# A change to a kernel

A Trainium2 kernel in raw Bass for eight cores. Each change is traced through the code before it is run; then its result is given, and at the end why.

## The inputs

From the reference program:

~~~python
kernel_name = 'mk_hybrid_d1_jaxref_1024_02ed6e'
~~~

The reference program's inputs, by name, type and shape, before any split over the cores:

~~~text
L0_attn_a_x: float32 [16, 2048, 1024]
L0_attn_a_Wq: float32 [1024, 1024]
L0_attn_a_bq: float32 [1024]
L0_attn_a_Wk: float32 [1024, 1024]
L0_attn_a_bk: float32 [1024]
L0_attn_a_Wv: float32 [1024, 1024]
L0_attn_a_bv: float32 [1024]
L0_attn_a_Wo: float32 [1024, 1024]
L0_attn_b_Wq: float32 [1024, 1024]
L0_attn_b_Wk: float32 [1024, 1024]
L0_attn_b_Wv: float32 [1024, 1024]
L0_attn_b_Wo: float32 [1024, 1024]
L0_attn_b_bo: float32 [1024]
L0_ffn_Wp1: float32 [1024, 128]
L0_ffn_bp1: float32 [128]
L0_ffn_Wp2: float32 [128, 8]
L0_ffn_bp2: float32 [8]
L0_ffn_W1: float32 [8, 1024, 2048]
L0_ffn_b1: float32 [8, 2048]
L0_ffn_W2: float32 [8, 2048, 1024]
L0_ffn_b2: float32 [8, 1024]
L0_ffn_Wo: float32 [1024, 1024]
L0_ffn_bo: float32 [1024]
~~~

## The kernel

This version passes the check below. Parts that the changes do not touch are left out, as marked.

~~~python
import numpy as np
from contextlib import ExitStack
import concourse.bass as bass
import concourse.mybir as mybir
from concourse.bass_utils import run_bass_kernel_spmd
from concourse.bass_core_rust import IndirectOffsetOnAxis
F32 = mybir.dt.float32
BF16 = mybir.dt.bfloat16
I32 = mybir.dt.int32
ALU = mybir.AluOpType
AX = mybir.AxisListType
AF = mybir.ActivationFunctionType
B, S, D = 16, 2048, 1024
H, HD = 16, 64
NSEQ = 2
NT = S // 128
NG = S // 512
NCH = D // 128
FF = 2048
NFC = FF // 128
# ... lines 21 to 101 left out
class Table:
# ... lines 103 to 109 left out
    def N(self, sem, key=None, by=1):
        self.n[sem] = self.n.get(sem, 0) + by
        if key is not None:
            self.at[sem, key] = self.n[sem]
        return by
    def V(self, sem, key):
        return self.at[sem, key] if self.known else self.at.get((sem, key), 1)
    def last(self, sem):
        return self.n[sem]
def emit(nc, T):
    N, V, last = T.N, T.V, T.last
# ... lines 121 to 124 left out
    wks = nc.dram_tensor("wks", [128, NCH, D], BF16, kind="Internal")
    dr = {}
    for name, shape in [
        ("aWqT", [D, D]), ("aWkT", [D, D]), ("aWvT", [D, D]), ("aWoT", [D, D]),
        ("abq_fm", [128, NCH]), ("abk_fm", [128, NCH]), ("abv", [1, D]),
# ... lines 130 to 133 left out
        ("fb1r", [NEXP * 128, NFC]), ("fb2r", [NEXP * 128, NCH]),
        ("fWo", [D, D]), ("fbo", [1, D]),
    ]:
        dr[name] = nc.dram_tensor(name, shape, F32, kind="ExternalInput")
    sm = {name: es.enter_context(nc.semaphore(name)) for name in SEMS}
# ... lines 139 to 147 left out
    ident = sb("ident", [128, 128], BF16)
    psw = sb("psw", [128, 128], BF16)
    one1 = sb("one1", [128, 1])
    mask2 = sb("mask2", [128, 2], BF16)
    rev8 = sb("rev8", [128, NEXP])
    grid = sb("grid", [128, NFC])
    lnk = sb("lnk", [128, 1])
    mhalf = sb("mhalf", [128, 2])
# ... lines 156 to 159 left out
    idxw2 = sb("idxw2", [128, NSEQ, NFC], I32)
    idxb = sb("idxb", [128, NSEQ], I32)
    b1f = sb("b1f", [128, NSEQ, NFC])
    b2f = sb("b2f", [128, NSEQ, NCH])
    area = place[0]
    def put(off, name, shape, dt=F32):
        place[0] = area + int(off * KB)
        return sb(name, shape, dt)
    w_v = put(0, "a_wv", [128, NCH, D], BF16)
    w_q = put(16, "a_wq", [128, NCH, D], BF16)
    w_o = put(32, "a_wo", [128, NCH, D], BF16)
    k_sb = put(48, "k_sb", [128, NCH, S], BF16)
    w_k = put(80, "a_wk", [128, NCH, D], BF16)
    v_sb = put(80, "v_sb", [128, NT, NCH, 192], BF16)
    ring5 = [put(128 + 8 * i, f"ring5_{i}", [128, NCH, 512], BF16) for i in range(5)]
    cos_t = put(168, "cos_t", [128, S], BF16)
    sin_t = put(172, "sin_t", [128, S], BF16)
# ... lines 177 to 180 left out
    bv_bc = put(188, "bv_bc", [128, D], BF16)
    raw = put(190, "raw", [128, 2, 512], BF16)
    rt1 = put(192, "rt1", [128, 2, 512], BF16)
    rt2 = put(194, "rt2", [128, 2, 512], BF16)
    a_xt = put(196, "a_xt", [128, 2, D])
    a_xn = put(204, "a_xn", [128, D], BF16)
# ... lines 187 to 193 stand in the diff
    tg1 = sb("t_g1", [128, 512])
    tsh = sb("t_sh", [128, 512])
    tcb = sb("t_cb", [128, 512])
    tcs = sb("t_cs", [128, 2, 512], BF16)
    sels = sb("t_sels", [128, 2, NG, 128], BF16)
    frow = sb("t_frow", [1, 128])
    fcol = sb("t_fcol", [128, 1])
    poff = sb("t_poff", [128, 1])
    class Layer:
        pass
    def layer(n, w1, w2, wo, h, xnT, rs, bo, xn, xt, more):
# ... lines 205 to 208 left out
        f.wo = put(wo, f"wof{n}", [128, NCH, D], BF16)
        f.h = put(h, f"h_sb{n}", [128, NFC, 512], BF16)
# ... lines 211 to 219 left out
    def router_place(tag, off, off_w):
        r = Layer()
        r.wp1 = put(off_w, f"wp1_{tag}", [128, NCH, NAV])
        r.ones = put(off, f"ones_{tag}", [128, 128])
# ... lines 224 to 236 left out
        r.base = sb(f"sbase_{tag}", [128, 3])
        return r
    R_ = {(1, 0): router_place("a", 180, 184), (1, 1): router_place("f1", 200, 196),
          (3, 0): router_place("b", 132, 128), (3, 1): router_place("f3", 200, 196)}
# ... lines 241 to 270 left out
    half = [wide[0][:, 0, :], wide[0][:, 1, :], wide[1][:, 0, :], wide[1][:, 1, :]] + [b[:] for b in bank]
# ... lines 272 to 286 left out
        tt = flip_at(s, ci)
        return ([t0, t0 + 1] if ci == 0 else []) + ([tt + 2] if tt is not None and tt + 2 < NT else [])
    def ln_buf(s, t):
        return t % 4 if s == 0 else 1 if t < 8 else 1 + t % 2
    def o_buf(s, t):
        return 0 if t < 12 else ((0, 2, 3, 0), (0, 1, 2, 3))[s][t - 12]
# ... lines 293 to 305 stand in the diff
        g.affine_select(out=p3[:, :, 1], in_=p3[:, :, 1], compare_op=ALU.not_equal,
# ... lines 307 to 337 stand in the diff
        i = place(key)
        g.wait_ge(sm["lns"], V("lns", key))
        g.tensor_scalar(rn[:, i, 0:1], mv[:, i, 1:2], EPS_LN, None, ALU.add).then_inc(sm["lnr"], N("lnr"))
        g.wait_ge(sm["lnr"], last("lnr"))
        g.tensor_tensor(rn[:, i, 0:1], rn[:, i, 0:1], mhalf[:, 0:1], ALU.pow).then_inc(sm["lnr"], N("lnr"))
        g.wait_ge(sm["lnr"], last("lnr"))
        g.tensor_scalar(rn[:, i, 1:2], mv[:, i, 0:1], rn[:, i, 0:1], -1.0, ALU.mult, ALU.mult
                        ).then_inc(sm["lnr"], N("lnr", key))
    def load_w(g, n, nm, dst, src):
        for hf in range(2):
            g.dma_start(dst[:, hf * 4:hf * 4 + 4, :],
# ... lines 349 to 365 stand in the diff
                for c in range(NCH):
# ... lines 367 to 375 stand in the diff
                pool_cos(g, "kev", (s, "q", 0, c), c, 0)
# ... lines 377 to 383 stand in the diff
                gather_w1(g, 1, 0, range(0, 4))
            for g_ in range(1, NG):
                for c in range(NCH):
                    pool_cos(g, "qev", (s, "q", g_, c), c, g_)
            if s == 0:
                for t in range(8):
                    pool_rstd(g, (n, 1, t))
            else:
                g.wait_ge(sm["qmm"], V("qmm", (s, "q", NG - 1, NCH - 1)))
                for k in range(4):
                    pool_rstd(g, (1, k))
                    gather_w1(g, 1, 0, range(4 + k, 5 + k))
                gather_w2(g, 1, 0, range(0, 8))
    def pool_cos(g, sem, key, c, g_):
# ... lines 398 to 401 left out
        g.tensor_tensor(rt1[:, c % 2, :], raw[:, c % 2, :], cos_t[:, g_ * 512:(g_ + 1) * 512], ALU.mult
# ... lines 403 to 409 left out
    def gather_w1(g, n, s, cs):
        for c in cs:
            g.indirect_dma_start(F_[n].w1[s][:, c, :], None, dr["fW1"][:],
                                 IndirectOffsetOnAxis(idxw1[:, s, c:c + 1], 0)
                                 ).then_inc(sm[f"g1{c}"], N(f"g1{c}", (n, s), 16))
            if c == NCH - 1:
                g.indirect_dma_start(b1f[:, s, :], None, dr["fb1r"][:], IndirectOffsetOnAxis(idxb[:, s:s + 1], 0)
                                     ).then_inc(sm["gb1"], N("gb1", (n, s), 16))
    def gather_w2(g, n, s, cs):
        for c in cs:
            if c >= 8:
                g.wait_ge(sm[f"g2{c % 8}"], V(f"g2{c % 8}", (n, s, c - 8)))
            g.indirect_dma_start(F_[n].w2[s][c // 8][:, c % 8, :], None, dr["fW2"][:],
                                 IndirectOffsetOnAxis(idxw2[:, s, c:c + 1], 0)
                                 ).then_inc(sm[f"g2{c % 8}"], N(f"g2{c % 8}", (n, s, c), 16))
            if c == NFC - 1:
                g.indirect_dma_start(b2f[:, s, :], None, dr["fb2r"][:], IndirectOffsetOnAxis(idxb[:, s:s + 1], 0)
                                     ).then_inc(sm["gb2"], N("gb2", (n, s), 16))
    def pool_router_ones(g, n, s):
        g.wait_ge(sm["rl3"], V("rl3", (n, s)))
        g.memset(R_[n, s].ones[:], 1.0).then_inc(sm["rpl"], N("rpl", (n, s, "ones")))
    def pool_router(g, n, s):
        r = R_[n, s]
        g.wait_ge(sm["rdv"], V("rdv", (n, s, "var")))
        g.tensor_tensor(r.var[:], r.var[:], mhalf[:, 0:1], ALU.pow).then_inc(sm["rpl"], N("rpl", (n, s, "rstd")))
    def pool_ffn(g, n):
        f = F_[n]
        if n == 1:
            g.wait_ge(sm["pv"], V("pv", (1, NG * NCH * NT - 1)))
            gather_w2(g, n, 0, range(8, NFC))
            g.wait_ge(sm["om"], V("om", (0, 1, NT - 1, 1)))
        g.wait_ge(sm["bo3"], V("bo3", n))
        load_w(g, n, "wo", f.wo, dr["fWo"])
        for G in range(2 * NG):
            if G == 1:
                pool_router_ones(g, n, 1)
            if G + 1 < 2 * NG:
                for tl in range(4):
                    pool_rstd(g, (n, (G + 1) * 4 + tl))
            elif n == 1:
                for j in range(2):
                    pool_rstd(g, (2, j))
            if G == NG - 1:
                g.wait_ge(sm["hm"], V("hm", (n, NG - 1, NFC - 1)))
# ... lines 454 to 465 left out
            if G == NG - 1:
                g.wait_ge(sm["gb2"], V("gb2", (n, 0)))
                gather_w2(g, n, 1, range(8, NFC))
# ... lines 469 to 472 left out
        if n == 1:
            g.wait_ge(sm["hm"], V("hm", (n, 2 * NG - 1, NFC - 1)))
            load_w(g, 2, "wv", x_v, dr["bWvT"])
            load_w(g, 2, "wo", x_o, dr["bWoT"])
    def pool_attn_b(g, n):
# ... lines 478 to 481 left out
        for j in range(nj):
# ... lines 483 to 496 left out
            g.tensor_tensor(qn_[:, j % 2, :].rearrange("p (h d) -> p h d", h=H),
                            eq[:, j % 2, :].rearrange("p (h d) -> p h d", h=H),
                            sm16[:, :, None].broadcast_to([128, H, HD]), ALU.mult
                            ).then_inc(sm["qn"], N("qn", (n, j)))
            if j + 2 < nj:
                pool_rstd(g, (n, j + 2))
            if extra(j + 1) is not None:
                pool_rstd(g, (3, extra(j + 1)))
# ... lines 505 to 511 left out
            elif 4 <= i < 8:
                gather_w2(g, 3, 0, range(2 * i - 8, 2 * i - 6))
            elif i == 8:
                g.wait_ge(sm["bq_"], V("bq_", (n, nj - 1, 1)))
                gather_w2(g, 3, 0, range(8, NFC))
# ... lines 517 to 523 left out
    def load_x(sy, n, key, sem, dst, s, t):
        sy.dma_start(dst, rows(dsrc(n, s), t)).then_inc(sm[sem], N(sem, key, 16))
    def store_x(sy, n, key, src, s, t):
        i = stores[0] % 4
        if stores[0] >= 4:
            sy.wait_ge(sm[f"sd{i}"], last(f"sd{i}"))
# ... lines 530 to 535 left out
    def all_stored(sy):
        for i in range(4):
            sy.wait_ge(sm[f"sd{i}"], last(f"sd{i}"))
    def load_kv(sy, s, t):
        b = ln_buf(s, t)
        load_x(sy, 0, (0, s, t), f"ld{b}", x_buf[b], s, t)
    def load_o(sy, s, t):
        b = o_buf(s, t)
        load_x(sy, 0, (0, "o", s, t), f"ld{b}", x_buf[b], s, t)
    def store_o(sy, s, t):
        sy.wait_ge(sm["res"], V("res", (0, s, t, 1)))
        store_x(sy, 0, (0, s, t), x_buf[o_buf(s, t)], s, t)
    def load_router(sy, n, s):
# ... lines 549 to 551 left out
        sy.dma_start(r.wp1[:], dr["fWp1"].rearrange("(c p) f -> p c f", p=128)
                     ).then_inc(sm["rl0"], N("rl0", (n, s), 16))
        sy.dma_start(r.bp1[:], dr["fbp1"][:]).then_inc(sm["rl1"], N("rl1", (n, s), 16))
        sy.dma_start(r.wp2[:], dr["fWp2"][:]).then_inc(sm["rl2"], N("rl2", (n, s), 16))
        sy.dma_start(r.bp2[:], dr["fbp2"][0:1, :].partition_broadcast(128)
                     ).then_inc(sm["rl3"], N("rl3", (n, s), 16))
    def sp_attn_a(sy, n):
        sy.dma_start(bq_c[:], dr["abq_fm"][:]).then_inc(sm["bq"], N("bq", n, 16))
        sy.dma_start(bk_c[:], dr["abk_fm"][:]).then_inc(sm["bk"], N("bk", n, 16))
        for t in range(NT):
# ... lines 562 to 571 stand in the diff
                    stored(sy, (0, s, t - 1))
                elif s == 0:
                    sy.wait_ge(sm["lna"], V("lna", (n, 0, 12)))
                load_o(sy, s, t)
                for r in (2 * (t - 8), 2 * (t - 8) + 1):
# ... lines 577 to 582 left out
                    elif t >= 8 and r < 4:
                        if r > 0:
                            sy.wait_ge(sm["lnv"], V("lnv", (1, r - 1)))
                        load_x(sy, 1, (1, "pre", r), "ldp", x_buf[1], 0, r)
                store_o(sy, s, t)
            if s == 0:
                sy.wait_ge(sm["wks"], V("wks", n))
                sy.wait_ge(sm["pv"], V("pv", (s, NG * NCH * NT - 1)))
                for hf in range(2):
                    sy.dma_start(w_k[:, hf * 4:hf * 4 + 4, :], wks[:, hf * 4:hf * 4 + 4, :]
# ... lines 593 to 628 left out
    def sp_ffn(sy, n):
# ... lines 630 to 635 left out
        sy.dma_start(f.bo[:], dr["fbo"][0:1, :].partition_broadcast(128)).then_inc(sm["bo3"], N("bo3", n, 16))
# ... lines 637 to 640 left out
        for k in range(nk):
# ... lines 642 to 646 left out
            if k == nk - 5 and n == 1:
                sy.wait_ge(sm["rdv"], V("rdv", (n, 1, "idx")))
                sy.dma_start(bbo_bc[:], dr["bbo"][0:1, :].partition_broadcast(128)).then_inc(sm["bo"], N("bo", 2, 16))
                sy.wait_ge(sm["hm"], V("hm", (n, 2 * NG - 1, NFC - 1)))
# ... lines 651 to 680 left out
    def pe_flip(t, src, bk, sem, key):
        for c in range(NCH):
            ins = t.transpose(flip(bk)[:, c, :], src[:, c * 128:(c + 1) * 128], ident[:])
        ins.then_inc(sm[sem], N(sem, key))
# ... lines 685 to 688 left out
    def pe_a_flip(t, n, s, tt):
        t.wait_ge(sm["lna"], V("lna", (n, s, tt)))
        if tt > 1 and ln_sem(s, tt - 2) == "lna":
            t.wait_ge(sm["tra"], V("tra", (n, s, tt - 2)))
# ... lines 693 to 699 stand in the diff
    def pe_router(t, n, s, step, bk):
        r = R_[n, s]
        if step == 0:
            t.wait_ge(sm["xl"], V("xl", (n, s)))
            t.wait_ge(sm["rpl"], V("rpl", (n, s, "ones")))
            ins = t.matmul(half[bk][:, 0:8], r.ones[:], r.xl[:], start=True, stop=True)
        elif step == 1:
            t.wait_ge(sm["rdv"], V("rdv", (n, s, "sq")))
            ins = t.matmul(half[bk][:, 8:16], r.ones[:], r.xq[:], start=True, stop=True)
        elif step == 2:
# ... lines 710 to 730 left out
    def pe_swap(t, s, kind, g_, c):
        key = (s, kind, g_, c)
        t.wait_ge(sm["kev"], V("kev", key))
        prev = before_chunk(key, 2)
        if prev and prev[1:3] in (("k", 0), ("k", 1), ("k", 2), ("k", 3), ("q", 0)):
# ... lines 736 to 748 stand in the diff
        return t.matmul(half[bk], slot_q(s, qg)[:, cc, tl * 128:(tl + 1) * 128],
                        w_o[:, cc, hf * 512:(hf + 1) * 512], start=(cc == 0), stop=(cc == NCH - 1))
    def pe_last_out(t, n, s, u):
# ... lines 752 to 759 left out
    def pe_v(t, n, s, i, after):
        g_, tl, hf = i // 8, i // 2 % 4, i % 2
        if after is not None:
            t.wait_ge(sm["vev"], V("vev", (s, after)))
        for cc in range(NCH):
            if s == 0 and i < 2 and cc % 4 == 0:
                t.wait_ge(sm[f"wv{cc // 4}"], V(f"wv{cc // 4}", n))
            ins = t.matmul(half[4 + hf], slot_x(s, g_)[:, cc, tl * 128:(tl + 1) * 128],
                           w_v[:, cc, hf * 512:(hf + 1) * 512], start=(cc == 0), stop=(cc == NCH - 1))
        ins.then_inc(sm["vmm"], N("vmm", (s, i)))
    def v_order(s):
        return list(range(NG * 8)) if s == 0 else [12, 13] + [i for i in range(NG * 8) if i not in (12, 13)]
    def pe_attn_a(t, n, s):
        vo = v_order(s)
# ... lines 774 to 780 stand in the diff
                pe_v(t, n, s, vo[hh], None)
            pe_early_flip(t, (n, 1, 7))
            t.wait_ge(sm["trd"], V("trd", (n, 1, 7)))
            for u in range(8):
                pe_last_out(t, n, 0, u)
        for g_ in range(NG):
            if ln_sem(s, g_ * 4 + 3) == "lna":
# ... lines 788 to 793 stand in the diff
                if tt is not None:
                    pe_a_flip(t, n, s, tt)
                if s == 1 and (g_, c) in ((1, 3), (2, 0), (2, 5), (3, 4)):
# ... lines 797 to 799 left out
        for c in range(NCH):
            pe_chunk(t, n, s, "q", 0, c, w_q, "wq")
# ... lines 802 to 823 left out
        def value_halves(i, rg):
            hp, kc = i // 16 % 8, i % 16
            if rg != turn[0]:
                t.wait_ge(sm["pvh"], last("pvh"))
            for hh in range(2):
# ... lines 829 to 831 left out
                ins = t.matmul(half[4 + hh], v_sb[r, kc, hp, hh * 64:hh * 64 + 128],
# ... lines 833 to 838 left out
        def values_whole(i):
            hp, kc = i // 16 % 8, i % 16
            for hh in range(2):
                ins = t.matmul(half[4 + hh], v_sb[:, kc, hp, hh * 64:hh * 64 + 128],
# ... lines 843 to 850 left out
        def query_half(qg, r, k):
# ... lines 852 to 854 left out
            if k == 8:
                t.wait_ge(sm["qmh"], last("qmh"))
            ins = t.matmul(half[6], w_q[rows2[rg], cc, r * 128:(r + 1) * 128], slot_x(s, qg + 1)[rows2[rg], cc, :],
# ... lines 858 to 862 left out
        def out_half(qg, r, k):
# ... lines 864 to 866 left out
            if k == 0:
                if qg == 1 and r == 0:
                    for hf in range(2):
                        t.wait_ge(sm[f"wo{hf}"], V(f"wo{hf}", n))
# ... lines 871 to 873 left out
            if k in (7, 15):
                t.wait_ge(sm["omh"], last("omh"))
            tl, hf = r // 2, r % 2
            ins = t.matmul(half[7], slot_q(s, qg - 1)[rows2[rg], cc, tl * 128:(tl + 1) * 128],
                           w_o[rows2[rg], cc, hf * 512:(hf + 1) * 512], start=(k == 0), stop=(k == 15))
# ... lines 879 to 898 left out
        t.wait_ge(sm["ones"], V("ones", s))
# ... lines 900 to 926 left out
    def pe_hidden(t, n, G, fc):
# ... lines 928 to 934 left out
        if fc > 1 or G > 0:
            t.wait_ge(sm["hev"], V("hev", (n, G, fc - 2) if fc > 1 else (n, G - 1, NFC - 2 + fc)))
# ... lines 937 to 942 left out
    def pe_ffn(t, n, done):
        f = F_[n]
        for G in range(2 * NG):
# ... lines 946 to 973 left out
            for u in range(8):
# ... lines 975 to 980 left out
                for jc in range(NCH):
                    if u == 0:
                        t.wait_ge(sm["rev"], V("rev", (n, G, jc)))
                        if G == 0 and jc % 4 == 0:
                            t.wait_ge(sm[f"wo{jc // 4}"], V(f"wo{jc // 4}", n))
# ... lines 986 to 993 left out
    def pe_attn_b(t, n):
# ... lines 995 to 1037 left out
        for j in range(nj + 1):
            p = j - 1
            if j < nj:
# ... lines 1041 to 1043 left out
                proj(j, x_q, "wq", 0, "bq_")
            if p >= 0:
                t.wait_ge(sm["qn"], V("qn", (n, p)))
                pe_flip(t, qn_[:, p % 2, :], 5, "qt", (n, p))
# ... lines 1048 to 1054 left out
            if j < nj:
                if j > 1:
                    t.wait_ge(sm["res"], V("res", (n, j - 2, 1)))
                proj(j, x_k, "wk", 6, "bk_")
# ... lines 1059 to 1065 left out
            if e is not None:
                t.wait_ge(sm["lna"], V("lna", (3, e)))
                pe_flip(t, b_xne[:], 5, "tr", (3, e))
            if 0 <= step < 4:
                pe_router(t, 3, 0, step, 5)
            if j < nj:
                t.wait_ge(sm["qsm"], V("qsm", (n, j, "sub")))
                proj(j, x_v, "wv", 0, "bv_")
# ... lines 1074 to 1083 left out
            elif 0 <= step < 4:
# ... lines 1085 to 1090 left out
            if p >= 0:
# ... lines 1092 to 1096 left out
                for hf in range(2):
                    for c in range(NCH):
                        if p == 0 and c % 4 == 0:
                            t.wait_ge(sm[f"wo{c // 4}"], V(f"wo{c // 4}", n))
                        ins = t.matmul(half[6 + hf], af[:, p % 2, c, :], x_o[:, c, hf * 512:(hf + 1) * 512],
# ... lines 1102 to 1123 stand in the diff
            step(v.tensor_single_scalar(tg1[:], tcb[:], float(lim), cmp))
            step(v.tensor_tensor(tq[:], tq[:], tg1[:], fix))
        step(v.scalar_tensor_tensor(ang[:], tq[:], -TWO_PI_HI, ang[:], ALU.mult, ALU.add))
        step(v.tensor_scalar_mul(tq[:], tq[:], -TWO_PI_LO))
        step(v.tensor_add(ang[:], ang[:], tq[:]))
        step(v.tensor_scalar(ang[:], ang[:], float(np.pi), float(-np.pi), ALU.min, ALU.max), "ang")
        v.wait_ge(sm["sin"], V("sin", "half"))
        step(v.tensor_mul(tcb[:], tsh[:], tsh[:]))
        step(v.tensor_scalar(tcs[:, 0, :], tcb[:], -2.0, 1.0, ALU.mult, ALU.add), "cos")
    def dve_stats(v, key, x, ld, ldkey):
# ... lines 1134 to 1138 left out
        v.wait_ge(sm["lns"], last("lns"))
        v.bn_aggr(mv[:, i, :], st6[:, i % 8, :, :]).then_inc(sm["lns"], N("lns", key))
    def dve_early(v, key, prev, ld, ldkey):
        dve_stats(v, key, x_buf[1], ld, ldkey)
        if prev:
            v.wait_ge(sm["tr"], V("tr", prev))
        v.wait_ge(sm["lnr"], V("lnr", key))
        i = place(key)
        v.tensor_scalar(a_xn[:], x_buf[1], rn[:, i, 0:1], rn[:, i, 1:2], ALU.mult, ALU.add
                        ).then_inc(sm["lnv"], N("lnv", key))
    def dve_early_out(v, key, dst):
        v.wait_ge(sm["tr"], V("tr", key))
        v.tensor_copy(dst, flip(6)).then_inc(sm["trd"], N("trd", key))
    def dve_kv_stats(v, s, t):
        b = ln_buf(s, t)
        dve_stats(v, (0, s, t), x_buf[b], f"ld{b}", (0, s, t))
    def dve_rotate(v, key, psem, bk, dst):
        s, kind, g_, c = key
        v.wait_ge(sm[psem], V(psem, key))
        v.tensor_tensor(rt2[:, c % 2, :], half[bk], sin_t[:, g_ * 512:(g_ + 1) * 512], ALU.mult
                        ).then_inc(sm["rope"], N("rope", (key, "t2")))
        v.wait_ge(sm["rope"], last("rope"))
        v.wait_ge(sm["pt1"], V("pt1", key))
        v.tensor_tensor(dst, rt1[:, c % 2, :], rt2[:, c % 2, :], ALU.add).then_inc(sm["rope"], N("rope", key))
    PAIRS = [i ^ 1 for i in range(32)]
    def dve_rotate_own(v, key, dst):
        s, kind, g_, c = key
        v.wait_ge(sm["qev"], V("qev", key))
        v.stream_shuffle(rt2[:, c % 2, :], raw[:, c % 2, :], PAIRS).then_inc(sm["shf"], N("shf", key))
        v.wait_ge(sm["shf"], last("shf"))
        v.tensor_tensor(rt2[:, c % 2, :], rt2[:, c % 2, :], sin_t[:, g_ * 512:(g_ + 1) * 512], ALU.mult
                        ).then_inc(sm["rope"], N("rope", (key, "t2")))
        v.wait_ge(sm["rope"], last("rope"))
        v.wait_ge(sm["pt1"], V("pt1", key))
        v.tensor_tensor(dst, rt1[:, c % 2, :], rt2[:, c % 2, :], ALU.add).then_inc(sm["rope"], N("rope", key))
    def dve_last_out(v, s, u):
        dve_residual(v, s, (NG - 1) * 8 + u, 6 + u % 2)
    def dve_residual(v, s, u, bk):
        tt, hf = u // 2, u % 2
# ... lines 1178 to 1181 left out
        x = x_buf[b][:, hf * 512:(hf + 1) * 512]
        v.tensor_tensor(x, x, half[bk], ALU.add).then_inc(sm["res"], N("res", (0, s, tt, hf)))
    def dve_v(v, n, s, i):
        tt, hf = i // 2, i % 2
        v.wait_ge(sm["vmm"], V("vmm", (s, i)))
        v.tensor_tensor(v_sb[:, tt, hf * 4:hf * 4 + 4, :].rearrange("p c (b d) -> p c b d", b=3)[:, :, 0:3:2, :],
                        half[4 + hf].rearrange("p (c b d) -> p c b d", c=4, b=2),
                        bv_bc[:, hf * 512:(hf + 1) * 512].rearrange("p (c b d) -> p c b d", c=4, b=2),
                        ALU.add).then_inc(sm["vev"], N("vev", (s, i)))
# ... lines 1191 to 1199 stand in the diff
            for i in vo[:2]:
                dve_v(v, n, s, i)
            for u in range(8):
                dve_last_out(v, 0, u)
        for g_ in range(NG):
            sl = slice(g_ * 512, (g_ + 1) * 512)
# ... lines 1206 to 1213 stand in the diff
        for c in range(NCH):
            dve_rotate(v, (s, "q", 0, c), "pmm", 2 + c % 2, slot_q(s, 0)[:, c, :])
        if s == 0:
            v.wait_ge(sm["bv"], V("bv", (n, s)))
            v.wait_ge(sm["wks"], V("wks", n))
# ... lines 1219 to 1226 left out
        def normalize(i):
            dst = slot_q(s, i // 8)[:, i % 8, :]
            v.wait_ge(sm["nev"], last("nev"))
            v.tensor_copy(pv_s[0:64, :], pv_x[64:128, 0, :])
            v.tensor_copy(pv_s[64:128, :], pv_x[0:64, 1, :]).then_inc(sm["nrm"], N("nrm"))
            v.wait_ge(sm["nrm"], last("nrm"))
            v.reciprocal(pv_s[:], pv_s[:]).then_inc(sm["nrm"], N("nrm"))
            v.wait_ge(sm["nrm"], last("nrm"))
            for hh in range(2):
                r = slice(hh * 64, hh * 64 + 64)
                ins = v.tensor_tensor(dst[r, :], pv_x[r, hh, :], pv_s[r, :], ALU.mult)
            ins.then_inc(sm["nrm"], N("nrm", (s, i)))
        def query(i):
# ... lines 1240 to 1245 left out
            v.tensor_scalar(raw[:, i % 2, :], half[6], bq_c[:, i % 8:i % 8 + 1], None, ALU.add
                            ).then_inc(sm["qev"], N("qev", key))
        for i in range(NG * NCH + 1):
# ... lines 1249 to 1266 left out
            elif qg == NG - 1 and r < 4:
                dve_early(v, (1, r), (1, r - 1) if r > 0 else (n, 1, NT - 1), "ldp", (1, "pre", r))
    def dve_router(v, n, s, part, bk):
        r = R_[n, s]
        def step(ins, key=None):
            ins.then_inc(sm["rdv"], N("rdv", key and (n, s, key)))
            v.wait_ge(sm["rdv"], last("rdv"))
        if part != 2:
            v.wait_ge(sm["rpe"], V("rpe", (n, s, part)))
        if part == 0:
# ... lines 1277 to 1280 left out
        elif part == 1:
            step(v.reduce_sum(r.var[:], half[bk][:, 8:16], axis=AX.X), "sum2")
            step(v.tensor_scalar(r.var[:], r.var[:], 1.0 / D, EPS_LN, ALU.mult, ALU.add), "var")
            v.wait_ge(sm["rpl"], V("rpl", (n, s, "rstd")))
            step(v.tensor_scalar(r.xl[:], r.xl[:], r.var[:], None, ALU.mult), "xl")
        elif part == 2:
            v.wait_ge(sm["rac"], V("rac", (n, s)))
            step(v.tensor_copy(r.gateb[:], r.gate[:].broadcast_to([128, 128])), "gcb")
        else:
# ... lines 1290 to 1295 left out
            step(v.tensor_scalar(r.sel[:], r.sel[:], -1.0, float(NEXP), ALU.mult, ALU.add))
            v.tensor_scalar_mul(r.base[:, 0:1], r.sel[:], float(D))
            v.tensor_scalar_mul(r.base[:, 1:2], r.sel[:], float(FF))
            step(v.tensor_scalar_mul(r.base[:, 2:3], r.sel[:], 128.0))
# ... lines 1300 to 1302 left out
    def dve_ffn(v, n):
        f = F_[n]
        def flip_out(k):
            v.wait_ge(sm["tr"], V("tr", (n, k)))
# ... lines 1307 to 1313 left out
        for G in range(2 * NG):
            for tl in range(4):
# ... lines 1316 to 1325 left out
                v.wait_ge(sm["prep"], last("prep"))
# ... lines 1327 to 1334 left out
            elif n == 1:
                for j in range(2):
                    dve_stats(v, (2, j), b_xt[:, b_slot(j), :], f"ld{b_slot(j)}", (2, j))
            for u in range(8):
# ... lines 1339 to 1342 left out
                v.scalar_tensor_tensor(x, half[4 + hf], 0.3, x, ALU.mult, ALU.add
                                       ).then_inc(sm["res"], N("res", (n, k, hf)))
    def dve_attn_b(v, n):
# ... lines 1346 to 1350 left out
        def residual(j):
            v.wait_ge(sm["padd"], V("padd", (n, j)))
            for hf in range(2):
                x = b_xt[:, b_slot(j), hf * 512:(hf + 1) * 512]
                v.wait_ge(sm["om"], V("om", (n, j, hf)))
                v.tensor_tensor(x, x, half[6 + hf], ALU.add).then_inc(sm["res"], N("res", (n, j, hf)))
        stored(v, (1, nj - 8))
        stored(v, (1, nj - 6))
        for j in range(nj + 2):
# ... lines 1360 to 1362 left out
            if 0 <= p < nj:
                if p % NT == 0:
                    v.memset(kk[:, 0, :], EPS_B / SCALE_B).then_inc(sm["ksd"], N("ksd"))
                v.wait_ge(sm["ksd"], last("ksd"))
                v.wait_ge(sm["ks"], V("ks", (n, p)))
                v.tensor_tensor(kk[:, 1, :], kk[:, 0, :], ks8[:, :, 0], ALU.add).then_inc(sm["ksd"], N("ksd"))
                v.wait_ge(sm["ksd"], last("ksd"))
                v.reciprocal(rk[:], kk[:]).then_inc(sm["ksd"], N("ksd"))
                v.wait_ge(sm["ksd"], last("ksd"))
                v.tensor_tensor(kk[:, 0, :], kk[:, 0, :], ks8[:, :, 1], ALU.add
                                ).then_inc(sm["ksd"], N("ksd", (n, p, "rd")))
                v.wait_ge(sm["qt"], V("qt", (n, p)))
                for b in range(2):
                    ins = v.tensor_tensor(qts[:, p % 2, :, b * 64:(b + 1) * 64], flip(5)[:, :, b * 64:(b + 1) * 64],
                                          rk[:, b, :][:, :, None].broadcast_to([128, NCH, 64]), ALU.mult)
                ins.then_inc(sm["qte"], N("qte", (n, p)))
            if j < nj:
                v.wait_ge(sm["bq_"], V("bq_", (n, j, 1)))
                v.reduce_max(mx16[:], qv, axis=AX.X).then_inc(sm["qsm"], N("qsm"))
                v.wait_ge(sm["qsm"], last("qsm"))
# ... lines 1383 to 1395 left out
                v.wait_ge(sm["qsm"], last("qsm"))
# ... lines 1397 to 1401 left out
                for hf in range(2):
                    sl = slice(hf * 512, (hf + 1) * 512)
                    ins = v.scalar_tensor_tensor(kp[:, j % 2, sl], kps[hf], 0.0, ek[:, sl], ALU.max, ALU.add)
# ... lines 1405 to 1411 left out
    def dve_program(v):
        for s in range(NSEQ):
            dve_attn_a(v, 0, s)
# ... lines 1415 to 1428 stand in the diff
        a.activation(dst, x, AF.Identity, bias=rn[:, i, 1:2], scale=rn[:, i, 0:1]
                     ).then_inc(sm["lna"], N("lna", key))
    def act_router(a, n, s, bk):
        r = R_[n, s]
        a.wait_ge(sm["rpe"], V("rpe", (n, s, 2)))
        a.wait_ge(sm["rl1"], V("rl1", (n, s)))
# ... lines 1435 to 1443 stand in the diff
                   ).then_inc(sm["tra"], N("tra", (n, s, tt)))
        def chunk(kind, g_, c, bias):
            key = (s, kind, g_, c)
# ... lines 1447 to 1449 left out
                psem = "pmm" if prev[1] == "k" or prev[2] == 0 else "shf"
                a.wait_ge(sm[psem], V(psem, prev))
                a.wait_ge(sm["pt1"], V("pt1", prev))
# ... lines 1453 to 1468 stand in the diff
                    if tt + 1 < NT:
                        tile(tt + 1)
# ... lines 1471 to 1485 left out
    def act_ffn(a, n, done):
        f = F_[n]
        def tile(k):
            if k > 5:
                a.wait_ge(sm["tr"], V("tr", (n, k - 2)))
            act_ln(a, (n, k), f.xt[:, k % 8, :], f.xn[:, k % 2, :])
        for G in range(2 * NG):
# ... lines 1493 to 1497 left out
            for fc in range(done if G == 0 else 0, NFC):
# ... lines 1499 to 1505 left out
            for jc in range(NCH):
# ... lines 1507 to 1515 left out
                elif G + 1 < 2 * NG:
# ... lines 1517 to 1520 left out
                elif n == 1 and jc in (3, 5):
                    act_b_ln(a, 2, jc // 2 - 1)
    def act_b_ln(a, n, j):
        if j > 1:
            a.wait_ge(sm["tr"], V("tr", (n, j - 2)))
        act_ln(a, (n, j), b_xt[:, b_slot(j), :], b_xn[:, j % 2, :])
    def act_attn_b(a, n):
        nj = NSEQ * NT
        att8 = half[4].rearrange("p (c t) -> p c t", c=NCH)
        def flip_out(j):
            a.wait_ge(sm["tr"], V("tr", (n, j)))
            if j > 1:
                a.wait_ge(sm["bv_"], V("bv_", (n, j - 2, 1)))
            a.copy(b_xnT[:, j % 2, :, :], flip(6 if j == 0 else 5)).then_inc(sm["tra"], N("tra", (n, j)))
        def context_out(j, b):
# ... lines 1536 to 1543 left out
            for hh in range(2):
                r = slice(hh * 64, hh * 64 + 64)
                ins = a.copy(cn[r, b, :, r], wide[1][r, :, :].rearrange("p a (c e) -> p (a c) e", c=4)[:, :, r])
            ins.then_inc(sm["cne"], N("cne", (n, j, b)))
        def attention_out(j, b):
# ... lines 1549 to 1553 left out
            a.copy(af[:, j % 2, :, b * 64:(b + 1) * 64], att8).then_inc(sm["aev"], N("aev", (n, j, b)))
        flip_out(0)
        for j in range(nj + 1):
# ... lines 1557 to 1565 left out
            if e is not None:
                a.wait_ge(sm["tr"], V("tr", (3, e)))
                a.copy(F_[3].xnT[0][:, :, e * 128:(e + 1) * 128], flip(5)).then_inc(sm["tra"], N("tra", (3, e)))
            if j - NT == 5:
                act_router(a, 3, 0, 5)
            if j < nj:
# ... lines 1572 to 1587 left out
                for hf in range(2):
                    a.wait_ge(sm["bv_"], V("bv_", (n, j, hf)))
                    a.copy(vb[:, j % 2, hf * 512:(hf + 1) * 512], half[hf]).then_inc(sm["vcp"], N("vcp", (n, j, hf)))
# ... lines 1591 to 1602 left out
            if e is not None:
                if e > 0:
                    a.wait_ge(sm["tr"], V("tr", (3, e - 1)))
# ... lines 1606 to 1667 left out
    for core in range(ncores):
        out[core * NSEQ:(core + 1) * NSEQ] = np.asarray(res.results[core]["yout"]).reshape(NSEQ, S, D)
    return out
~~~

## The check

Each version is built for the chip and then run in the instruction-level simulator with its race detector on. The run must end, and the outputs must be finite and agree with the reference within bounds. A version can fail by a data race, a semaphore race, a deadlock, NaN or inf, wrong values, a read of memory that it has not written, or a refusal by the build. The simulator fills memory that was never written with NaN and refuses most reads of bytes that still belong to an earlier tile. The race detector takes semaphore waits and drains, with what follows from them, as order. Queue order serves between TensorE's matmuls and transposes, except in the row-tile case below; on another engine it does not order a compute instruction's write after an earlier compute instruction's read, whatever the distance. It also counts as data races, when nothing orders them, two engines on one PSUM bank and 32-partition quadrant, reads included; two matmuls from different row tiles of one tiling mode into one bank and quadrant; and two Pool instructions in which different Q7 cores both read or both write the same 16 partitions, the cores being counted from each operand's start partition. A wait on an engine's compute instruction covers its earlier compute instructions. Most reads of SBUF or PSUM bytes last written under another tensor's name are refused, padding included.

## Change 1, to the kernel above

~~~diff
--- before.py
+++ after.py
@@ -187,7 +187,9 @@
     bq_c = put(206, "bq_c", [128, NCH])
     bk_c = sb("bk_c", [128, NCH])
     x_buf = [a_xt[:, 0, :], a_xt[:, 1, :], a_xe[:, 0, :], a_xe[:, 1, :]]
-    pos = put(48, "t_pos", [128, 512])
+    a_xn2 = put(184, "a_xn2", [128, D], BF16)
+    xn_of = [a_xn, a_xn2]
+    pos = put(100, "t_pos", [128, 512])
     ang = sb("t_ang", [128, 512])
     tq = sb("t_tq", [128, 512])
     tqi = sb("t_tqi", [128, 512], I32)
@@ -293,13 +295,36 @@
     def ln_sem(s, t):
         return "lnv" if s == 1 and t < 8 else "lna"
     def pool_init(g):
+        load_w(g, 0, "wk", w_k, dr["aWkT"])
         g.memset(ident[:], 0.0).then_inc(sm["const"], N("const"))
+        g.memset(mhalf[:], -0.5)
+        g.memset(one1[:], 1.0).then_inc(sm["const"], N("const"))
+        for b in range(NG):
+            g.wait_ge(sm["const"], last("const"))
+            g.memset(poff[32 * b:32 * b + 32, :], float(512 * b)).then_inc(sm["const"], N("const"))
+        g.wait_ge(sm["const"], last("const"))
+        f3 = frow[:].rearrange("p (b i) -> p b i", b=NG)
+        for i in range(32):
+            ins = g.memset(f3[:, :, i], float(np.float32(10000.0 ** (-i / 32.0))))
+        ins.then_inc(sm["const"], N("const"))
+        g.wait_ge(sm["const"], last("const"))
+        g.iota(pos[:], pattern=[[1, 512]], base=0, channel_multiplier=0, allow_small_or_imprecise_dtypes=True)
+        g.wait_ge(sm["const"], last("const"))
+        g.affine_select(out=ident[:], in_=ident[:], compare_op=ALU.not_equal, fill=1.0, base=0,
+                        pattern=[[-1, 128]], channel_multiplier=1).then_inc(sm["const"], N("const", "first"))
         g.memset(psw[:], 0.0).then_inc(sm["const"], N("const"))
         g.memset(mask2[:], 1.0).then_inc(sm["const"], N("const"))
         g.memset(sels[:], 0.0).then_inc(sm["const"], N("const"))
         g.wait_ge(sm["const"], last("const"))
-        g.affine_select(out=ident[:], in_=ident[:], compare_op=ALU.not_equal,
-                        fill=1.0, base=0, pattern=[[-1, 128]], channel_multiplier=1)
+        for b in range(NG):
+            for k in range(2):
+                for two in range(2):
+                    s4 = sels[:, k, b, :].rearrange("p (h i two) -> p h i two", h=2, two=2)[:, :, :, two]
+                    g.affine_select(out=s4, in_=s4, compare_op=ALU.not_equal,
+                                    fill=-1.0 if (k, two) == (1, 0) else 1.0, base=-32 * b,
+                                    pattern=[[0, 2], [-1, 32]], channel_multiplier=1)
+        for tt in range(4):
+            pool_rstd(g, (0, 0, tt))
         p3 = psw[:].rearrange("p (i two) -> p i two", two=2)
         g.affine_select(out=p3[:, :, 0], in_=p3[:, :, 0], compare_op=ALU.not_equal,
                         fill=1.0, base=-1, pattern=[[-2, 64]], channel_multiplier=1)
@@ -307,31 +332,11 @@
                         fill=1.0, base=0, pattern=[[-2, 64]], channel_multiplier=1)
         g.affine_select(out=mask2[:, 0:1], in_=mask2[:, 0:1], compare_op=ALU.is_ge,
                         fill=0.0, base=63, pattern=[[0, 1]], channel_multiplier=-1)
-        for b in range(NG):
-            for k in range(2):
-                for two in range(2):
-                    s4 = sels[:, k, b, :].rearrange("p (h i two) -> p h i two", h=2, two=2)[:, :, :, two]
-                    g.affine_select(out=s4, in_=s4, compare_op=ALU.not_equal,
-                                    fill=-1.0 if (k, two) == (1, 0) else 1.0, base=-32 * b,
-                                    pattern=[[0, 2], [-1, 32]], channel_multiplier=1)
-        g.memset(v_sb[:, 6:, :, 64:128], 1.0)
-        g.memset(one1[:], 1.0)
-        g.memset(mhalf[:], -0.5)
         g.memset(lnk[:], float(-np.log(SCALE_B)))
-        g.iota(pos[:], pattern=[[1, 512]], base=0, channel_multiplier=0, allow_small_or_imprecise_dtypes=True)
         g.iota(rev8[:], pattern=[[-1, NEXP]], base=NEXP, channel_multiplier=0,
                allow_small_or_imprecise_dtypes=True)
-        ins = g.iota(grid[:], pattern=[[128, NFC]], base=0, channel_multiplier=1,
-               allow_small_or_imprecise_dtypes=True)
-        ins.then_inc(sm["const"], N("const"))
-        for b in range(NG):
-            g.wait_ge(sm["const"], last("const"))
-            g.memset(poff[32 * b:32 * b + 32, :], float(512 * b)).then_inc(sm["const"], N("const"))
-        g.wait_ge(sm["const"], last("const"))
-        f3 = frow[:].rearrange("p (b i) -> p b i", b=NG)
-        for i in range(32):
-            ins = g.memset(f3[:, :, i], float(np.float32(10000.0 ** (-i / 32.0))))
-        ins.then_inc(sm["const"], N("const", "all"))
+        g.iota(grid[:], pattern=[[128, NFC]], base=0, channel_multiplier=1,
+               allow_small_or_imprecise_dtypes=True).then_inc(sm["const"], N("const", "all"))
     def place(key):
         return 8 + key[1] if key[0] == 3 and key[1] < 4 else key[-1] % 8
     def pool_rstd(g, key):
@@ -349,17 +354,12 @@
                         src.rearrange("(c p) j -> p c j", p=128)[:, hf * 4:hf * 4 + 4, :]
                         ).then_inc(sm[f"{nm}{hf}"], N(f"{nm}{hf}", n, 16))
     def pool_attn_a(g, n):
-        load_w(g, n, "wk", w_k, dr["aWkT"])
-        load_w(g, n, "wq", w_q, dr["aWqT"])
-        load_w(g, n, "wv", w_v, dr["aWvT"])
-        load_w(g, n, "wo", w_o, dr["aWoT"])
         for s in range(NSEQ):
             if s > 0:
                 g.wait_ge(sm["nrm"], V("nrm", (s - 1, NG * NCH - 1)))
-            g.dma_start(bv_bc[:], dr["abv"][0:1, :].partition_broadcast(128)).then_inc(sm["bv"], N("bv", (n, s), 16))
-            if s == 0:
-                for tt in range(4):
-                    pool_rstd(g, (n, s, tt))
+            if s > 0:
+                g.dma_start(bv_bc[:], dr["abv"][0:1, :].partition_broadcast(128)
+                            ).then_inc(sm["bv"], N("bv", (n, s), 16))
             for g_ in range(NG):
                 if s == 1 and g_ == 1:
                     pool_router_ones(g, 1, 0)
@@ -367,9 +367,20 @@
                     tiles = stats_at(s, g_ * 8 + c)
                     if (g_, c) == (0, 0):
                         pool_rstd(g, (n, s, tiles.pop(0)))
+                    if s == 0 and c == 0:
+                        g.wait_ge(sm["sin"], V("sin", 2 * g_))
                     pool_cos(g, "kev", (s, "k", g_, c), c, g_)
                     for tt in tiles:
                         pool_rstd(g, (n, s, tt))
+                    if s == 0 and c == 7:
+                        if g_ == 0:
+                            load_w(g, n, "wq", w_q, dr["aWqT"])
+                        elif g_ == 1:
+                            load_w(g, n, "wv", w_v, dr["aWvT"])
+                            g.dma_start(bv_bc[:], dr["abv"][0:1, :].partition_broadcast(128)
+                                        ).then_inc(sm["bv"], N("bv", (n, s), 16))
+                        elif g_ == 2:
+                            load_w(g, n, "wo", w_o, dr["aWoT"])
                 if s == 1 and g_ == 1:
                     pool_router(g, 1, 0)
             for c in range(NCH):
@@ -377,7 +388,7 @@
             g.wait_ge(sm["pmm"], V("pmm", (s, "k", NG - 1, NCH - 1)))
             if s == 0:
                 g.wait_ge(sm["wks"], V("wks", n))
-            g.memset(v_sb[:, 0:6, :, 64:128], 1.0).then_inc(sm["ones"], N("ones", s))
+            g.memset(v_sb[:, 0:6 if s else NT, :, 64:128], 1.0).then_inc(sm["ones"], N("ones", s))
             if s == 1:
                 g.wait_ge(sm["rdv"], V("rdv", (1, 0, "idx")))
                 g.wait_ge(sm["vmm"], V("vmm", (s, NG * 8 - 1)))
@@ -562,10 +573,9 @@
             if t > 3:
                 sy.wait_ge(sm["lna"], V("lna", (n, 0, t - 4)))
             load_kv(sy, 0, t)
-            if t == 8:
-                for hf in range(2):
-                    sy.wait_ge(sm[f"wk{hf}"], V(f"wk{hf}", n))
-                sy.dma_start(wks[:], w_k[:]).then_inc(sm["wks"], N("wks", n, 16))
+        for hf in range(2):
+            sy.wait_ge(sm[f"wk{hf}"], V(f"wk{hf}", n))
+        sy.dma_start(wks[:], w_k[:]).then_inc(sm["wks"], N("wks", n, 16))
         for s in range(NSEQ):
             for t in range(12):
                 if t > 0:
@@ -693,7 +703,7 @@
         elif s > 0:
             t.wait_ge(sm["res"], V("res", (n, 0, NT - 1, tt % 2)))
             t.wait_ge(sm["trd"], V("trd", (n, s, 7)))
-        pe_flip(t, a_xn[:], 6 + tt % 2, "tr", (n, s, tt))
+        pe_flip(t, xn_of[tt % 2][:], 6 + tt % 2, "tr", (n, s, tt))
     def pe_early_flip(t, sem_key):
         t.wait_ge(sm["lnv"], V("lnv", sem_key))
         pe_flip(t, a_xn[:], 6, "tr", sem_key)
@@ -736,13 +746,15 @@
             t.wait_ge(sm["rope"], V("rope", (prev, "t2")))
         t.matmul(half[2 + c % 2], psw[:], raw[:, c % 2, :], start=True, stop=True
                  ).then_inc(sm["pmm"], N("pmm", key))
-    def pe_tables(t):
-        t.wait_ge(sm["tab"], V("tab", "cos"))
-        t.wait_ge(sm["sin"], V("sin", "sin"))
-        for i in range(2 * NG):
-            if i > 1:
+    def pe_tables(t, b):
+        if b == 0:
+            t.wait_ge(sm["const"], V("const", "all"))
+            t.wait_ge(sm["tab"], V("tab", "cos"))
+            t.wait_ge(sm["sin"], V("sin", "sin"))
+        for i in (2 * b, 2 * b + 1):
+            if b > 0:
                 t.wait_ge(sm["sin"], V("sin", i - 2))
-            t.matmul(half[4 + i % 2], sels[:, i % 2, i // 2, :], tcs[:, i % 2, :], start=True, stop=True
+            t.matmul(half[4 + i % 2], sels[:, i % 2, b, :], tcs[:, i % 2, :], start=True, stop=True
                      ).then_inc(sm["frq"], N("frq", i))
     def pe_out_mm(t, s, qg, u, cc, bk):
         tl, hf = u // 2, u % 2
@@ -774,7 +786,6 @@
         if s == 0:
             for tt in range(4):
                 pe_a_flip(t, n, s, tt)
-            pe_tables(t)
         else:
             for hh in range(2):
                 t.wait_ge(sm["nev"], V("nev", (0, NG * NCH - 1, hh)))
@@ -788,6 +799,8 @@
                 t.wait_ge(sm["tra"], V("tra", (n, s, g_ * 4 + 3)))
             for c in range(NCH):
                 pe_chunk(t, n, s, "k", g_, c, w_k, "wr" if s else "wk")
+                if s == 0 and g_ == 0 and c % 2 == 0:
+                    pe_tables(t, c // 2)
                 if (g_, c) != (0, 0):
                     pe_swap(t, *before_chunk((s, "k", g_, c), 1))
                 tt = flip_at(s, g_ * 8 + c)
@@ -1102,22 +1115,24 @@
                                        start=(c == 0), stop=(c == NCH - 1))
                     ins.then_inc(sm["om"], N("om", (n, p, hf)))
     def pe_program(t):
-        t.wait_ge(sm["const"], V("const", "all"))
+        t.wait_ge(sm["const"], V("const", "first"))
         t.matmul(half[0][:, 0:1], frow[:], one1[0:1, :], start=True, stop=True).then_inc(sm["frq"], N("frq", "col"))
         for s in range(NSEQ):
             pe_attn_a(t, 0, s)
         pe_ffn(t, 1, 0)
         pe_attn_b(t, 2)
         pe_ffn(t, 3, 6)
-    def dve_tables(v):
+    def dve_tables(v, part):
         def step(ins, key=None):
             ins.then_inc(sm["tab"], N("tab", key))
             v.wait_ge(sm["tab"], last("tab"))
-        v.wait_ge(sm["frq"], V("frq", "col"))
-        step(v.tensor_copy(fcol[:], half[0][:, 0:1]))
-        step(v.tensor_scalar(ang[:], pos[:], poff[:], fcol[:], ALU.add, ALU.mult))
-        step(v.tensor_scalar(tq[:], ang[:], float(1.0 / (2 * np.pi)), 0.5, ALU.mult, ALU.add))
-        step(v.tensor_copy(tqi[:], tq[:]))
+        if part == 0:
+            v.wait_ge(sm["frq"], V("frq", "col"))
+            step(v.tensor_copy(fcol[:], half[0][:, 0:1]), "col")
+            step(v.tensor_scalar(ang[:], pos[:], poff[:], fcol[:], ALU.add, ALU.mult))
+            step(v.tensor_scalar(tq[:], ang[:], float(1.0 / (2 * np.pi)), 0.5, ALU.mult, ALU.add))
+            step(v.tensor_copy(tqi[:], tq[:]))
+            return
         step(v.tensor_copy(tq[:], tqi[:]))
         step(v.scalar_tensor_tensor(tcb[:], tq[:], -TWO_PI_HI, ang[:], ALU.mult, ALU.add))
         for lim, cmp, fix in ((np.pi, ALU.is_gt, ALU.add), (-np.pi, ALU.is_lt, ALU.subtract)):
@@ -1191,9 +1206,10 @@
     def dve_attn_a(v, n, s):
         vo = v_order(s)
         if s == 0:
+            dve_tables(v, 0)
             for tt in range(4):
                 dve_kv_stats(v, s, tt)
-            dve_tables(v)
+            dve_tables(v, 1)
         else:
             dve_early_out(v, (n, 1, 7), slot_x(1, 1)[:, :, 3 * 128:4 * 128])
             v.wait_ge(sm["bv"], V("bv", (n, s)))
@@ -1206,8 +1222,8 @@
             for c in range(NCH):
                 for tt in stats_at(s, g_ * 8 + c):
                     dve_kv_stats(v, s, tt)
-                if s == 0 and g_ == 0 and c == 0:
-                    v.wait_ge(sm["sin"], V("sin", 2 * NG - 1))
+                if s == 0 and c == 0:
+                    v.wait_ge(sm["sin"], V("sin", 2 * g_ + 1))
                 dve_rotate(v, (s, "k", g_, c), "pmm", 2 + c % 2, k_sb[:, c, sl])
                 if s == 1 and (g_, c) in ((1, 2), (1, 7), (2, 4), (3, 3)):
                     dve_router(v, 1, 0, ((1, 2), (1, 7), (2, 4), (3, 3)).index((g_, c)), 4)
@@ -1415,14 +1431,15 @@
         dve_ffn(v, 1)
         dve_attn_b(v, 2)
         dve_ffn(v, 3)
-    def act_tables(a):
+    def act_sines(a):
         a.wait_ge(sm["tab"], V("tab", "ang"))
         a.activation(tsh[:], ang[:], AF.Sin, scale=0.5).then_inc(sm["sin"], N("sin", "half"))
         a.activation(tcs[:, 1, :], ang[:], AF.Sin).then_inc(sm["sin"], N("sin", "sin"))
-        for i in range(2 * NG):
-            b, dst = i // 2, (cos_t, sin_t)[i % 2]
+    def act_tables(a, b):
+        for i in (2 * b, 2 * b + 1):
             a.wait_ge(sm["frq"], V("frq", i))
-            a.copy(dst[:, b * 512:(b + 1) * 512], half[4 + i % 2]).then_inc(sm["sin"], N("sin", i))
+            a.copy((cos_t, sin_t)[i % 2][:, b * 512:(b + 1) * 512], half[4 + i % 2]
+                   ).then_inc(sm["sin"], N("sin", i))
     def act_ln(a, key, x, dst):
         i = place(key)
         a.wait_ge(sm["lnr"], V("lnr", key))
@@ -1435,9 +1452,9 @@
         a.activation(r.gate[:], half[bk][:, 16:17], AF.Gelu, bias=r.bp1[:]).then_inc(sm["rac"], N("rac", (n, s)))
     def act_attn_a(a, n, s):
         def tile(tt):
-            if tt > 0:
-                a.wait_ge(sm["tr"], V("tr", (n, s, tt - 1)))
-            act_ln(a, (n, s, tt), x_buf[ln_buf(s, tt)], a_xn[:])
+            if tt > 1 and (s, tt) != (1, 9):
+                a.wait_ge(sm["tr"], V("tr", (n, s, 7 if s == 1 and tt == 8 else tt - 2)))
+            act_ln(a, (n, s, tt), x_buf[ln_buf(s, tt)], xn_of[tt % 2][:])
         def flip_out(tt):
             a.wait_ge(sm["tr"], V("tr", (n, s, tt)))
             a.copy(slot_x(s, tt // 4)[:, :, tt % 4 * 128:(tt % 4 + 1) * 128], flip(6 + tt % 2)
@@ -1453,16 +1470,20 @@
             a.activation(raw[:, c % 2, :], half[c % 2], AF.Identity, bias=bias[:, c:c + 1]
                          ).then_inc(sm["kev"], N("kev", key))
         if s == 0:
+            tile(0)
             for tt in range(4):
-                tile(tt)
+                if tt < 3:
+                    tile(tt + 1)
                 flip_out(tt)
-            act_tables(a)
+            act_sines(a)
             a.wait_ge(sm["bk"], V("bk", n))
             a.wait_ge(sm["bq"], V("bq", n))
         tile(8 if s else 4)
         for g_ in range(NG):
             for c in range(NCH):
                 chunk("k", g_, c, bk_c)
+                if s == 0 and g_ == 0 and c % 2 == 0:
+                    act_tables(a, c // 2)
                 tt = flip_at(s, g_ * 8 + c)
                 if tt is not None:
                     flip_out(tt)
~~~

### Trace

1. The hunks in order.
 - Placement: adds `a_xn2` at offset 184 (1024 bf16, 2 KiB, 184 to 186) and `xn_of`. Moves `pos` and the table scratch behind it from 48 to 100.
 - `pool_init`: starts the `w_k` load, reorders memsets, iotas and selects, adds const key "first", moves in the four `pool_rstd`, drops the `v_sb[:, 6:]` ones.
 - `pool_attn_a`: spreads the wq, wv, wo and bv loads over g_ = 0, 1, 2. Adds a `sin` wait. The ones memset covers all NT tiles for s = 0.
 - `sp_attn_a`: the `wks` copy moves after the load loop.
 - PE: flips read `xn_of[tt % 2]`. `pe_tables(t, b)` is split over chunks 0, 2, 4, 6. The start waits for "first".
 - DVE: `dve_tables` is split in two parts. The `sin` wait becomes one per g_.
 - ACT: `act_sines` and `act_tables(a, b)`. `tile` waits for `tr` of tt-2 and writes `xn_of[tt % 2]`.

2. Table scratch at 100. `pos`, `ang`, `tq`, `tqi`, `tg1`, `tsh`, `tcb`, `tcs` and `sels` take 2 KiB each, so they end at 118, plus `frow` (512 B) and small columns. `w_k` ends at 96, so the early load misses them. `v_sb` spans 80 to 128 and covers them. Can the ones memset hit live tables? It follows `g.wait_ge(sm["pmm"], V("pmm", (s, "k", NG - 1, NCH - 1)))`. PE reaches that matmul after `pe_tables(3)`, whose group waited on "cos" and "sin". Closed. For s = 1 only tiles 0 to 5 are refilled. The reloaded `w_k` ends at 96, which is 16/3 tiles, so tiles 6 up keep the s = 0 ones. Closed.

3. `pool_init`. Is `ident` zeroed before its select? Several `wait_ge(const, last)` lie between. `poff[32 * b:...]` has a wait before each b and one after the loop, so the core-to-partition shift is ordered. `sels`, `psw` and `mask2` are zeroed or set, then waited on. `mhalf` is earlier than counted const increments that Pool waits on, so `pool_rstd` may read it. `frow`, `one1`, `pos` and `poff` precede "first", which PE waits for before the column matmul. DVE waits for `frq` "col". `psw` and `sels` are covered by the "all" wait in `pe_tables(0)`, after chunk (0,0) and before the first swap. Closed.

4. Is there a cycle in the start-up? Pool passes "first", then `pool_rstd` waits for DVE statistics. DVE runs part 0, needing only PE's column matmul behind "first", then statistics of x tiles. Pool goes on to "all". PE meets "all" only after the four flips and chunk (0,0). ACT runs four tiles, `act_sines` (needs "ang" from part 1), tile 4, then chunk (0,0) and `act_tables(0)`. Pool's `pool_cos` at (0,0) waits for `sin` 0. ACT sets it before chunk 2, which is the first to need `pt1` of chunk 0. No cycle on the printed lines.

5. PSUM. `half[0]` is read into `fcol` by DVE and then overwritten by chunk (0,0). PE waits before that chunk for `tra` of tile 3, which descends from DVE statistics issued after `step(..., "col")` had waited. Ordered. `half[4]` and `half[5]`: for b > 0 PE waits `sin` i-2 before reuse. Closed.

6. Tables per group. `cos_t` and `sin_t` group g_ is gated by `sin` 2*g_ on Pool and 2*g_+1 on DVE, each at c = 0. At g_ = 0 that is 0 and 1, at g_ = 3 it is 6 and 7. All are issued within g_ = 0. Closed.

7. `a_xn` as a pair. s = 0: tile 0 and 1 write with no wait, tile 2 waits for `tr` of 0, tile 15 for `tr` of 13. s = 1: tile 8 waits for `tr` of 7, the early flip that read `a_xn`. Tile 9 skips the wait because `a_xn2` was last flipped in s = 0. Between the two buffers themselves this is sound.

8. Who else owns 184 to 186? `bv_bc` begins at 188 and `sin_t` ends at 176. The tiles in lines 177 to 180 are left out, so nothing is claimed of them. But `R_ = {(1, 0): router_place("a", 180, 184)` is printed, and `r.wp1 = put(off_w, f"wp1_{tag}", [128, NCH, NAV])` puts `wp1_a` at offset 184 in F32. Its bytes per partition are 8 * NAV * 4, so it starts on the first byte of `a_xn2`. The overlap in address is certain.

9. Is `wp1_a` live while `a_xn2` is in use? `load_router(1, 0)` writes it: `sy.dma_start(r.wp1[:], ...).then_inc(sm["rl0"], ...)`. At s = 1, g_ = 1 Pool calls `pool_router_ones(g, 1, 0)`, which waits for `rl3`, the last DMA of the same function. So the `wp1` DMA is issued before any `pool_cos` of g_ = 1. The reader is router step 2, at (2,5) in `(g_, c) in ((1, 3), (2, 0), (2, 5), (3, 4))`. The bytes must therefore hold `wp1` from before (1,0) until (2,5).

10. When does `a_xn2` get written in s = 1? `tile(8)` opens the pass into `a_xn`. The rest follow `flip_out(tt)` one by one, so odd tiles 9, 11, 13 and 15 write `xn_of[1]`, which is `a_xn2`. `flip_at` is left out. The flips are spread over K chunks: tiles 8 to 11 must be flipped before group 2 and 12 to 15 before group 3, which allows 24 chunks for eight flips. To finish before the `wp1` load, all of them would have to lie inside the eight chunks of g_ = 0. With any wider spread, tile 13 or 15 is written after the load.

11. Does anything order the two? ACT's `tile` waits for `tr` and, in `act_ln`, for `lnr`. Neither names `rl0`. `pool_router_ones` waits for `rl3` only, and the Trainium skill states that DMAs through one engine are not ordered. So the ACT write of an odd tile whose `lnr` comes before that `rl3` wait, and PE's flip read of it in `a_xn2`, likely stand unordered against the `wp1` DMA. Lines 549 to 551 and 593 to 628 may hold waits before the load, which could order it after an earlier ACT write, but they cannot order a later one behind the DMA.

12. If the schedule happens to order DMA then ACT, the step 2 matmul reads `wp1` bytes last written under `a_xn2`, which is refused. The unordered write pair is met earlier than that read.

13. Remaining places. `wks` moves after load 15, whose wait is `lna` of 11. `v_sb` writers wait for `wks`, so `w_k` is saved first. The wq, wv and wo loads are issued before PE needs them. `bv` keeps its keys (n, 0) and (n, 1). These close.

14. Ranking: the collision of `a_xn2` with the `wp1_a` DMA at offset 184 in the second sequence comes first. The refused read at router step 2 is its follow-on. The doubt left is the hidden flip schedule. The forecast is a data race between the router weight load and ACT's write, or PE's read, of `a_xn2`.

Verdict before the run: it fails with a data race (chance of passing: 17 in 100).

### Result

The version failed with a data race.

~~~text
RaceCondition: Single-core race (core 0)
WRITE(a_xn2_84) without proper synchronization with prior op WRITE(wp1_a_127) that updates rl0 to 16, but this WRITE only waited on rl0 >= 0. The prior op is SDMA packets on HWDGE queue of SP (qSPDynamicHW) engines 0,1,2,3,4,5,6,7,8,9,10,11,12,13,14,15 (#64 on engine 0).
Prior Instruction I-35829 :  SP DMACopy out=[dt.float32@wp1_a_127_set:[[1024, 128], [128, 8], [1, 128]]] in=[dt.float32@fWp1_set:[[128, 128], [16384, 8], [1, 128]]] queue=qSPDynamicHW mode=Copy oob_is_err=True cce_op=AluOpType.bypass single_packet=False ant_dge_precooked=True  update:S[rl0]+=16
Current Instruction I-30107 : ACT Activation out=[dt.bfloat16@a_xn2_84_set:[[1024, 128], [1, 1024]]] in=[dt.float32@a_xe_73_set:[[2048, 128], [1, 1024]], dt.float32@rn_53_set+3:[[24, 128], [1, 1]], dt.float32@rn_53_set+2:[[24, 128], [1, 1]], 0] func=ActivationFunctionType.Identity  update:S[lna]++1
~~~

## Trying a fix

Steps 8 to 11 found this fault. The SP DMACopy I-35829 fills `wp1_a` and raises `rl0` to 16; ACT's Activation I-30107 writes `a_xn2` with `rl0 >= 0`. The strides give `wp1_a` 1024 floats, 184 to 188. A repair by moving `a_xn2` needs 2 KiB idle throughout both K phases: 96 to 98 lies between `w_k` and the scratch.

~~~diff
--- before.py
+++ after.py
@@ -188,5 +188,5 @@
     bk_c = sb("bk_c", [128, NCH])
     x_buf = [a_xt[:, 0, :], a_xt[:, 1, :], a_xe[:, 0, :], a_xe[:, 1, :]]
-    a_xn2 = put(184, "a_xn2", [128, D], BF16)
+    a_xn2 = put(96, "a_xn2", [128, D], BF16)
     xn_of = [a_xn, a_xn2]
     pos = put(100, "t_pos", [128, 512])
~~~

On the printed lines, bytes 96 to 98 belong otherwise to `v_sb` tile 5, which spans 95 to 98. ACT writes tile 9 after the flip of tile 8, hence after PE's value matmuls of s = 0. The ones memset waits for the last K `pmm`, behind every flip, and refills tiles 0 to 5 at s = 1; the V results 10 and 11 rewrite the rest. Tile 6, filled early, starts at 98. The risks are an unprinted owner or a second fault hidden behind this one. Chance of passing: 82 in 100.

The patched version passed the check.

The pass confirms that 2 KiB at 96 give `a_xn2` bytes whose other uses are ordered against it in both sequences; the patched version was not run on a chip. The patch cures the fault: the buffer leaves the router's bytes, no wait is added, and nothing is given up, as the pair still alternates in both K phases. The unprinted owner that the forecast feared did not show. Where V results 10 and 11 of s = 1 are issued is in left-out lines.

## Why change 1 failed

Two tensors may share bytes only if their uses are ordered, here by a wait, and in s = 1 ACT's waits on `tr` and `lnr` before the write of tile 9 say nothing of the router load. Before the change, every normalised tile went through `a_xn` at 204, outside the bytes of `wp1_a`, and `tile` waited for the flip of tt-1.

A chip would likely be harmed (not run): by the code, the activations and the weights share bytes, and the router's matmul on `wp1` (its lines are left out) could take activations, or a flip could take weights.

The trace in hindsight. The forecast was right. Steps 8 to 11 decided it: the overlap at 184, the odd tiles of s = 1, and no wait on the router load. Step 10 rested on the left-out `flip_at` and step 11 on left-out load lines. The message settles the point. Its source `a_xe` at element offset 0 is `x_buf[2]`, which `ln_buf` gives to the odd tiles of s = 1, and `rn` at offsets 3 and 2 is slot 1 of `place`. So the write is already that of tile 9, earlier than the tile 13 or 15 that step 10 names. The refused read of step 12 was not reached; in the patched version `a_xn2` no longer shares bytes with `wp1_a`.

To carry over. When a new buffer is put at a hand-chosen offset, list every tensor whose bytes overlap it, helper calls such as `router_place` included, and check for each pass of the loop that the two lifetimes are ordered, by a wait or by what follows from one, or by queue order where that serves.
